# Deeper software pipeline over the edge batches: logits begun two batches ahead, scatter sums collected one batch late, and PSUM space reassigned to match

A Trainium2 kernel in Tile, reviewed for correctness before it was run.

## The reference

~~~python
import numpy as np
import jax
import jax.numpy as jnp
def _softmax(x, axis=-1):
    return jax.nn.softmax(x, axis=axis)
def _gelu(x):
    return jax.nn.gelu(x, approximate=True)
def _silu(x):
    return jax.nn.silu(x)
def _sigmoid(x):
    return jax.nn.sigmoid(x)
def _layernorm(x, axis=-1, eps=1e-05):
    m = jnp.mean(x, axis=axis, keepdims=True)
    v = jnp.var(x, axis=axis, keepdims=True)
    return (x - m) / jnp.sqrt(v + eps)
def _scatter_add(tgt, idx, src, axis=0):
    return tgt.at[idx].add(src)
def _segment_sum(src, seg, n):
    return jax.ops.segment_sum(src, seg, n)
kernel_name = 'mk_gnn_preln_d1_gnn_r8_49c34e'
def setup_inputs(seed: int=0):
    np.random.seed(seed)
    _w = jnp.asarray
    def _rec_inputs():
        import jax
        import jax.numpy as jnp
        _gk = jax.random.key(seed)
        x = -0.000202 + 1 * jax.random.normal(jax.random.fold_in(_gk, 1), (12500, 128), jnp.float32)
        _s = jax.random.randint(jax.random.fold_in(_gk, 2), (200000,), 0, 12500, jnp.int32)
        _d = jax.random.randint(jax.random.fold_in(_gk, 3), (200000,), 0, 12500, jnp.int32)
        _loop = jnp.arange(12500, dtype=jnp.int32)
        src = jnp.concatenate([_s, _d, _loop])
        dst = jnp.concatenate([_d, _s, _loop])
        _o = jnp.argsort(dst, stable=True)
        src = src[_o]
        dst = dst[_o]
        edge_attr_64 = 0.000155561 + 1.00019 * jax.random.normal(jax.random.fold_in(_gk, 11), (412500, 64), jnp.float32)
        return (x, src, dst, edge_attr_64)
    x, src, dst, edge_attr_64 = _rec_inputs()
    def _L0_gnn_setup():
        import jax, jax.numpy as jnp
        import numpy as np
        N_NODES, N_EDGES = (6250, 75000)
        NODE_DIM, EDGE_DIM = (128, 64)
        H, HD = (4, 32)
        key = jax.random.key(seed)
        k = jax.random.split(key, 6)
        node_features = jax.random.normal(k[0], (N_NODES, NODE_DIM), jnp.float32)
        edge_indices = jax.random.randint(k[1], (2, N_EDGES), 0, N_NODES, jnp.int32)
        edge_features = jax.random.normal(k[2], (N_EDGES, EDGE_DIM), jnp.float32)
        W_node = jax.random.normal(k[3], (H * HD, NODE_DIM), jnp.float32) / np.sqrt(NODE_DIM).astype(np.float32)
        W_edge = jax.random.normal(k[4], (H * HD, EDGE_DIM), jnp.float32) / np.sqrt(EDGE_DIM).astype(np.float32)
        a = jax.random.normal(k[5], (H, 3 * HD), jnp.float32)
        return {'node_features': node_features, 'edge_indices': edge_indices, 'edge_features': edge_features, 'W_node': W_node, 'W_edge': W_edge, 'a': a}
    _L0_gnn_all = _L0_gnn_setup()
    _L0_gnn_in = {k: v for k, v in _L0_gnn_all.items() if k in ('W_node', 'W_edge', 'a')}
    del _L0_gnn_all
    return {'x': x, 'src': src, 'dst': dst, 'edge_attr_64': edge_attr_64, 'L0_gnn_W_node': _L0_gnn_in['W_node'], 'L0_gnn_W_edge': _L0_gnn_in['W_edge'], 'L0_gnn_a': _L0_gnn_in['a']}
def reference(x, src, dst, edge_attr_64, L0_gnn_W_node, L0_gnn_W_edge, L0_gnn_a):
    import jax
    import jax.numpy as jnp
    def _L0_gnn_ref(node_features, edge_indices, edge_features, W_node, W_edge, a):
        import jax, jax.numpy as jnp
        import numpy as np
        N_NODES, N_EDGES = (6250, 75000)
        NODE_DIM, EDGE_DIM = (128, 64)
        H, HD = (4, 32)
        num_nodes = node_features.shape[0]
        num_edges = edge_indices.shape[1]
        h = (node_features @ W_node.T).reshape(num_nodes, H, HD)
        e = (edge_features @ W_edge.T).reshape(num_edges, H, HD)
        src, tgt = (edge_indices[0], edge_indices[1])
        h_src = h[src]
        h_tgt = h[tgt]
        att_in = jnp.concatenate([h_src, h_tgt, e], axis=-1)
        att = jnp.sum(att_in * a, axis=-1)
        att = jnp.where(att > 0, att, 0.2 * att)
        m = jnp.maximum(jax.ops.segment_max(att, tgt, num_segments=num_nodes), 0.0)
        ex = jnp.exp(att - m[tgt])
        ones = jnp.ones((num_edges,), node_features.dtype)
        deg = jax.ops.segment_sum(ones, tgt, num_segments=num_nodes)
        denom = jax.ops.segment_sum(ex, tgt, num_segments=num_nodes) + (num_edges - deg)[:, None] * jnp.exp(-m)
        w = ex / denom[tgt]
        h_prime = jax.ops.segment_sum(w[:, :, None] * h_src, tgt, num_segments=num_nodes)
        return h_prime.reshape(num_nodes, H * HD)
    edge_index = jnp.stack([src, dst])
    h = jnp.maximum(_layernorm(x, axis=-1), 0.0)
    x = x + _L0_gnn_ref(h, edge_index, edge_attr_64, L0_gnn_W_node, L0_gnn_W_edge, L0_gnn_a)
    return x
_drawn_inputs = setup_inputs
def setup_inputs(seed=0):
    import zlib
    import numpy as np
    out = dict(_drawn_inputs(seed))
    spreads = {}
    factors = {}
    for name, (base, spread) in spreads.items():
        noise = np.random.default_rng([zlib.crc32(name.encode()), seed]).standard_normal(out[name].shape)
        drawn = base * np.exp(spread * noise) if base else spread * noise
        out[name] = jnp.asarray(drawn.astype(out[name].dtype))
    for name, factor in factors.items():
        out[name] = (out[name] * factor).astype(out[name].dtype)
    return out
~~~

## The kernel before

This version passed the check below.

Parts that the change does not touch are left out, as marked.

~~~python
from contextlib import ExitStack
import concourse.bass as bass
import concourse.tile as tile
from concourse import mybir
from concourse.bass import ds
from concourse.masks import make_identity
from concourse._compat import with_exitstack
F32 = mybir.dt.float32
BF16 = mybir.dt.bfloat16
I32 = mybir.dt.int32
U8 = mybir.dt.uint8
AF = mybir.ActivationFunctionType
OP = mybir.AluOpType
AX = mybir.AxisListType
ENG = mybir.EngineType
P = 128
N = 12500
D = 128
E = 412500
K = 64
H = 4
HD = D // H
T = 7
CE = T * P
CT = 2 * T
NCH = -(-E // CE)
LAST = -(-(E - (NCH - 1) * CE) // P)
SB = 4
CB = 2 * SB - 1
NBT = -(-NCH // CB)
NSC = -(-((NBT + 1) * CB) // 2)
NC2 = NSC * 2
HALF = 4 * P
MB = 2
MC = MB * CB
W = 32
G = 4
RING = 3
NB = -(-N // P)
NQ = NB * (P // W)
GB = 7
XB = 9
XS = 3
R = 2 * SB * H
NQT = P // R
AW = HD + 3
HB = HD + 1
EROW = H * AW
ROW = EROW + H
SPLIT = 2 * AW
RUN = (G - 1) * ROW + SPLIT
BUF = max(CE, MC * 2 * AW, CB * H * AW)
BANKS = 2
BIG = 2.0**100
ROWSEMS = 8
WIDE = ROW * 4
LOGIT = EROW * 4
EPS = 1e-5
def tiles_of(c):
    return 0 if c >= NCH else T if c < NCH - 1 else LAST
def merges():
    pairs = [(b, b + MB - 1) for b in range(0, NBT - MB, MB)]
    return pairs + [(b, b) for b in range(len(pairs) * MB, NBT)]
def merge_of(b):
    return next((i, j) for i, j in merges() if i <= b <= j)
def chunks_of(first, last):
    return min((last + 1) * CB, NCH) - first * CB
def parts():
    got, b0 = [], 0
    for n in [GB] * 13 + [5, NB - 13 * GB - 5]:
# ... lines 71 to 91 left out
):
    nc = tc.nc
    NG = -(-NC2 // P)
    const = ctx.enter_context(tc.tile_pool(name="const", bufs=1))
    dram = ctx.enter_context(tc.tile_pool(name="dram", bufs=1, space=bass.MemoryType.DRAM))
    padded = dram.tile([NB * P + 1, ROW], F32, name="table")
    table = padded[:NB * P, :]
    table_b = padded.bitcast(U8).rearrange("n c -> (n c)")
    pens = dram.tile([NC2, CE + 1], F32, name="pens")
    ident = const.tile([P, P], F32, name="ident")
    make_identity(nc, ident)
    rsame = const.tile([P, W], F32, name="rsame")
    tsel = const.tile([P, P // W], F32, name="tsel")
    riota = const.tile([P, W], F32, name="riota")
    nc.gpsimd.iota(riota, pattern=[[1, W]], base=0, channel_multiplier=0,
                   allow_small_or_imprecise_dtypes=True)
    eps = const.tile([P, 1], F32, name="eps")
    nc.gpsimd.memset(eps, EPS)
    rcol = const.tile([P, 1], F32, name="rcol")
    floor = const.tile([P, NC2], F32, name="floor")
    acc = const.tile([P, NQ, AW], F32, name="acc")
    lastm = const.tile([P, NC2, 2], F32, name="lastm")
    new = const.tile([P, NC2], F32, name="new")
    nid = const.tile([P, NBT * 2], F32, name="nid")
    q0 = const.tile([1, NC2], I32, name="q0")
    least_b = const.tile([1, NC2], I32, name="least_b")
    wa3 = const.tile([P, SB, R], F32, name="wa3")
    ext = const.tile([P, NG, 2], F32, name="ext")
    base = const.tile([1, NC2], F32, name="base")
    bad = const.tile([1, NC2], F32, name="bad")
    left_row = bad[:, :NSC]
    logits = const.tile([P, T, R], F32, name="logits")
    nc.gpsimd.memset(logits, 0.0)
    pen_sb = const.tile([R, CE + 1], F32, name="pen_sb")
    nc.gpsimd.memset(pen_sb, 0.0)
    total = const.tile([1, 1], I32, name="total")
    twb = const.tile([P, 2, 2, R], F32, name="twb")
    nc.gpsimd.memset(twb, 0.0)
    gate = const.tile([P, 1], F32, name="gate")
    sums = [const.tile([W, 1], F32, name=f"sums{k}") for k in range(2)]
    carry_m = const.tile([P, 1], F32, name="carry_m")
    nc.gpsimd.memset(carry_m, 0.0)
    carry = const.tile([P, AW - 1], F32, name="carry")
    nc.gpsimd.memset(carry, 0.0)
    twb_sems = [tc.alloc_semaphore(f"twb{k}") for k in range(2)]
    twb_done = [0, 0]
    row_sems = [tc.alloc_semaphore(f"rows{k}") for k in range(ROWSEMS)]
    row_done = [0] * ROWSEMS
    indices = ctx.enter_context(tc.tile_pool(name="indices", bufs=3))
    def index(b):
        t = indices.tile([P, CB, 2, T], I32, name="ends")
        nc.sync.dma_start(t.rearrange("p q w t -> p (q w t)"), ends[:, b * CB * 2 * T:(b + 1) * CB * 2 * T])
        return t
    with (
        tc.manual_schedule(),
        tc.tile_pool(name="prep1", bufs=1) as p1,
        tc.tile_pool(name="prep2", bufs=2) as p2,
        tc.tile_pool(name="prep_ps", bufs=2, space=bass.MemoryType.PSUM) as pps,
    ):
        wn = p1.tile([P, D], F32, name="wn")
        nc.scalar.dma_start(wn, w_node)
        we = p1.tile([P, 2, K], F32, name="we")
        for s in range(2):
            nc.scalar.dma_start(we[:, s, :], w_edge)
        ac = p1.tile([P, 3], F32, name="ac")
        nc.scalar.dma_start(ac, a_col)
        first = p1.tile([P, 1], F32, name="first")
        nc.scalar.activation(first, eps, AF.Sqrt)
        pid = p1.tile([P, 1], I32, name="pid")
        nc.gpsimd.iota(pid, pattern=[[0, 1]], base=0, channel_multiplier=1)
        pr = p1.tile([P, 2], I32, name="pr")
        nc.vector.tensor_scalar(pr[:, 0:1], pid, W - 1, None, op0=OP.bitwise_and)
        nc.vector.tensor_scalar(pr[:, 1:2], pid, 5, None, op0=OP.arith_shift_right)
        prf = p1.tile([P, 2], F32, name="prf")
# ... lines 166 to 171 left out
        wall = p1.tile([P, ROW], F32, name="wall")
        nc.gpsimd.memset(wall, 0.0)
        rises, pens_sb = [], []
        def load_extents():
            for g in range(NG):
                n = min(P, NC2 - g * P)
                dch = p1.tile([P, CE], I32, name=f"dch{g}")
                nc.sync.dma_start(dch[:n, :], dstc[g * P:g * P + n, :])
                rise = p1.tile([P, CE - 1], I32, name=f"rise{g}")
                pen = p1.tile([P, CE + 1], F32, name=f"pen{g}")
# ... lines 182 to 196 left out
        def load_rows(b0, n):
# ... lines 198 to 200 left out
            s.x = p2.tile([P, XB, D], F32, name="xg", bufs=5)
# ... lines 202 to 207 left out
            s.stats = p2.tile([P, XB, 2, 3], F32, name="stats", bufs=5)
            s.units = []
            for i0 in range(0, n, XS):
                u = Rows()
                u.s, u.i0, u.m = s, i0, min(XS, n - i0)
                s.units.append(u)
            return s
        def measure(u):
            s = u.s
            for i in range(u.i0, u.i0 + u.m):
                nc.vector.bn_stats(s.stats[:, i, :, :].rearrange("p a b -> p (a b)"), s.x[:, i, :])
            if u is not s.units[-1]:
                return
            n = s.n
            tot = p2.tile([P, XB, 2], F32, name="tot", bufs=5)
            nc.vector.tensor_tensor(tot[:, :n, :], s.stats[:, :n, 0, 1:], s.stats[:, :n, 1, 1:], op=OP.add)
            dif = p2.tile([P, XB], F32, name="dif", bufs=5)
# ... lines 225 to 227 left out
            s.mean2, s.var = tot[:, :n, 0], dif[:, :n]
            measured.append(s)
        def root(s):
            n = s.n
            s.rstd = p2.tile([P, XB], F32, name="rstd", bufs=5)
            nc.scalar.activation(s.rstd[:, :n], s.var, AF.Sqrt, bias=eps, scale=1.0 / D)
            rooted.append(s)
        def deviate(s):
            n = s.n
            nc.vector.reciprocal(s.rstd[:, :n], s.rstd[:, :n])
            s.shift = p2.tile([P, XB], F32, name="shift", bufs=5)
            nc.vector.scalar_tensor_tensor(s.shift[:, :n], s.mean2, -0.5, s.rstd[:, :n], op0=OP.mult, op1=OP.mult)
        def normalize(u):
            s = u.s
            u.hn = p2.tile([P, XS, D], F32, name="hn", bufs=3)
            for i in range(u.m):
                k = slice(u.i0 + i, u.i0 + i + 1)
                if i == XS - 1 and u.i0 < 2 * XS:
                    nc.vector.tensor_scalar(u.hn[:, i, :], s.x[:, k, :].rearrange("p b d -> p (b d)"),
                                            s.rstd[:, k], s.shift[:, k], op0=OP.mult, op1=OP.add)
                else:
                    nc.scalar.activation(u.hn[:, i, :], s.x[:, k, :].rearrange("p b d -> p (b d)"), AF.Identity,
                                         scale=s.rstd[:, k], bias=s.shift[:, k])
        def turn(u):
            pt = pps.tile([P, XS, P], F32, name="pt")
# ... lines 253 to 255 left out
        def keep_turned(u):
            u.hT = p2.tile([P, XS, P], F32, name="hT", bufs=3)
            nc.vector.tensor_scalar(u.hT[:, :u.m, :], u.pt[:, :u.m, :], 0.0, None, op0=OP.max)
        def project(u):
            u.ph = pps.tile([P, XS, ROW], F32, name="ph")
            for i in range(u.m):
                nc.tensor.matmul(u.ph[:, i, :], u.hT[:, i, :], wall, start=True, stop=True)
        def keep_rows(u):
            s = u.s
            if u is s.units[0]:
                s.rows = p2.tile([P, XB, ROW], F32, name="rows")
            rows = s.rows[:, u.i0:u.i0 + u.m, :]
            nc.scalar.copy(rows, u.ph[:, :u.m, :])
            nc.gpsimd.memset(rows[:, :, :EROW].rearrange("p b (h k) -> p b h k", h=H)[:, :, :, HD:HD + 2], 1.0)
            return s if u is s.units[-1] else None
        def write(s):
            nc.scalar.dma_start(table[s.b0 * P:(s.b0 + s.n) * P, :].rearrange("(b p) c -> p b c", p=P),
                                s.rows[:, :s.n, :])
        starts = [sum(sizes[:i]) for i in range(len(sizes))]
        groups, units, measured, rooted = [], [], [], []
        def load_next():
            if len(groups) < len(sizes):
                s = load_rows(starts[len(groups)], sizes[len(groups)])
                groups.append(s)
                units.extend(s.units)
        for _ in range(5):
            load_next()
        ahead = 8
        for u in units[:ahead - 2]:
            measure(u)
            for s in rooted:
                deviate(s)
            rooted.clear()
            for s in measured:
                root(s)
            measured.clear()
        a_diag = p1.tile([P, 3, H], F32, name="a_diag")
        nc.vector.tensor_tensor(a_diag, ac[:, :, None].to_broadcast([P, 3, H]),
                                tsel[:, None, :].to_broadcast([P, 3, H]), op=OP.mult)
        pw = pps.tile([P, D], F32, name="pw", bufs=1)
# ... lines 296 to 298 left out
        pa = pps.tile([P, 2 * H], F32, name="pw", bufs=1)
        nc.tensor.matmul(pa, wn, a_diag[:, 0:2, :].rearrange("p j h -> p (j h)"), start=True, stop=True)
        nc.vector.tensor_copy(wall_h[:, :, AW - 1], pa[:, :H])
        nc.vector.tensor_copy(wall[:, EROW:], pa[:, H:])
        full = None
        k = -2
        while k < len(units):
            for s in rooted:
                deviate(s)
            rooted.clear()
            if 0 <= k:
                project(units[k])
            if k + 2 < len(units):
                normalize(units[k + 2])
            for s in measured:
                root(s)
            measured.clear()
            if full:
                write(full)
            if k + 2 < len(units):
                turn(units[k + 2])
                u = units[k + 2]
                if u is u.s.units[-1]:
                    load_next()
            full = keep_rows(units[k]) if 0 <= k else None
            if k + ahead < len(units):
                measure(units[k + ahead])
            if k + 2 < len(units):
                keep_turned(units[k + 2])
            if k == 4:
                early = [index(b) for b in range(2)]
                load_extents()
            k += 1
        write(full)
        nc.scalar.copy(acc.rearrange("p q d -> p (q d)"), carry_m.to_broadcast([P, NQ * AW]))
        pe = pps.tile([P, H], F32, name="pw", bufs=1)
# ... lines 335 to 341 left out
        pb = [pps.tile([P, NC2], F32, name=f"pb{k}", bufs=1) for k in range(2)]
# ... lines 343 to 347 left out
        low = p1.tile([P, NC2], F32, name="low")
        nc.vector.tensor_copy(low, pb[0])
        top = p1.tile([P, NC2], F32, name="top")
        nc.vector.tensor_tensor_scan(top, low, low, 0.0, op0=OP.max, op1=OP.max)
        off = p1.tile([P, NC2], F32, name="off")
# ... lines 353 to 357 left out
        bi = p1.tile([P, NC2], I32, name="bi")
        nc.vector.tensor_copy(bi, top)
        nc.vector.tensor_scalar(least_b, bi[0:1, :], float(WIDE), float(LOGIT), op0=OP.mult, op1=OP.add)
        bl = p1.tile([P, NC2], I32, name="bl")
        nc.vector.tensor_scalar(bl, bi, 5, None, op0=OP.arith_shift_right)
        nc.vector.tensor_copy(q0, bl[0:1, :])
        qn = p1.tile([P, NC2], F32, name="qn")
        nc.vector.tensor_copy(qn, bl)
        bm = p1.tile([P, NC2], F32, name="bm")
        nc.vector.tensor_scalar(bl, bi, W - 1, None, op0=OP.bitwise_and)
        nc.vector.tensor_copy(bm, bl)
        later = p1.tile([P, NC2], F32, name="later")
# ... lines 370 to 373 left out
        last = p1.tile([P, NC2], F32, name="last")
        nc.vector.memset(last, 1.0)
        nc.vector.tensor_copy(last[:, :NCH - 1], new[:, 1:NCH])
        nc.vector.tensor_scalar(new[:, 1:], new[:, 1:], -BIG, None, op0=OP.mult)
        nc.vector.tensor_tensor(lastm[:, :, 1], last, later, op=OP.mult)
        nc.vector.tensor_tensor(lastm[:, :, 0], last, lastm[:, :, 1], op=OP.subtract)
        for a in range(4):
            r = slice(a * W, (a + 1) * W)
            nc.vector.tensor_scalar(nid[r, :].rearrange("p (b k) -> p b k", k=2),
                                    top[r, 2 * a:2 * a + NBT * CB].rearrange("p (b q) -> p b q", q=CB)[:, :, 0:2], rcol[r, :],
                                    None, op0=OP.add)
    stack = ctx.enter_context(ExitStack())
    work = stack.enter_context(tc.tile_pool(name="work", bufs=1))
    rings = [stack.enter_context(tc.tile_pool(name=f"ring{k}", bufs=1)) for k in range(RING)]
    ps = stack.enter_context(tc.tile_pool(name="ps", bufs=1, space=bass.MemoryType.PSUM))
    bank = ps.tile([P, T * R + W + GB * 4 + NBT * 2], F32, name="exr")
    ex_ps = bank[:, :T * R].rearrange("p (t r) -> p t r", t=T)
    rows_ps = bank[:, T * R:T * R + W]
    em_ps = bank[:, T * R + W:T * R + W + GB * 4]
    nid_ps = bank[:, T * R + W + GB * 4:]
    nc.scalar.copy(rows_ps, riota)
    nc.scalar.copy(nid_ps, nid)
    hot = work.tile([P, T, CB, W], F32, name="hot")
    class Batch:
        pass
    def load(s):
        c0 = s.b * CB
        s.eft = work.tile([P, SB, CE], F32, name="eft")
        full = CB // 2
        nc.sync.dma_start(s.eft[:, :full, :], ef[c0 * K:c0 * K + full * P, :].rearrange("(j p) e -> p j e", p=P))
        nc.sync.dma_start(s.eft[:K, full, :], ef[c0 * K + full * P:(c0 + CB) * K, :])
        s.mem = work.tile([P, 2, CE], F32, name="mem")
        rows = dstc[c0:c0 + 2 * SB, :].rearrange("(a k) e -> a (k e)", k=2)
        nc.sync.dma_start(s.mem.bitcast(I32).rearrange("p k e -> p (k e)"),
                          rows[:, None, :].to_broadcast([4, W, 2 * CE]))
        _, at = nc.values_load_multi_w_load_instructions(
            least_b[0:1, c0:c0 + CB], engines=[ENG.SP], min_val=0, max_val=(NB * P - W) * WIDE + LOGIT,
            skip_runtime_bounds_check_because="a dst is at most N, and N + W at most NB * P")
        for i, v in enumerate(at):
            r = (i // 2) * W
            by_itself(nc.sync.dma_start(
                twb[r:r + W, s.b % 2, i % 2, i * H:(i + 1) * H].bitcast(U8),
                table_b[ds(v, W * WIDE)].rearrange("(r c) -> r c", c=WIDE)[:, :H * 4]),
                f"twb{s.b}", twb_sems, twb_done, s.b % 2)
        s.hs = rings[s.b % RING].tile([P, T * CB, ROW], F32, name="hs")
        s.tiles = []
        for t in range(T):
            for q in range(CB):
                if t < tiles_of(c0 + q):
                    s.tiles.append((t, q))
                else:
                    nc.vector.memset(s.hs[:, t * CB + q, :], 0.0)
    def gather(s, sums=None):
        if sums is not None:
            nc.gpsimd.tensor_copy(gate[:W, :], sums)
        for t, q in s.tiles:
            by_itself(nc.gpsimd.indirect_dma_start(
                out=s.hs[:, t * CB + q, :], out_offset=None, in_=table[:, :],
                in_offset=bass.IndirectOffsetOnAxis(ap=s.ends[:, q, 0, t:t + 1], axis=0)),
                f"rows{s.b}", row_sems, row_done, s.b % ROWSEMS)
    def by_itself(load, group, sems, done, k):
        load.then_inc(sems[k], 16)
        done[k] += 16
        tc.add_to_no_dep_group(group, load.ins)
        tc.no_tile_sem_insts.add(load.ins.name)
    def landed(engine, group, sems, done, k, *what):
        wait = engine.wait_ge(sems[k], done[k], synchronizes=[engine.lower_ap(w) for w in what])
        tc.declare_no_dep(wait.ins, group=group, reason="the semaphore counts these loads")
        tc.declare_fence(wait.ins, group=group)
    def load_pen(s):
        s.pen = pen_sb
        rows = pens[s.b * CB:(s.b + 1) * CB, :]
        nc.sync.dma_start(s.pen[:CB * H, :], rows[:, None, :].to_broadcast([CB, H, CE + 1]))
    def begin(s):
        for k in range(2):
            pair = 2 * s.b + k
            nc.vector.tensor_tensor(s.mem[:, k, :], s.mem[:, k, :].bitcast(I32),
                                    nid_ps[:, pair:pair + 1].to_broadcast([P, CE]), op=OP.is_equal)
        s.z = ps.tile([R, CE], F32, name="z")
        for part in (slice(0, HALF), slice(HALF, CE)):
            for j in range(SB):
                n = P if 2 * j + 1 < CB else K
                nc.tensor.matmul(s.z[:, part], wa3[:n, j, :], s.eft[:n, j, part], start=(j == 0), stop=False)
        landed(nc.tensor, f"twb{s.b}", twb_sems, twb_done, s.b % 2, twb[:, s.b % 2, :, :])
        for part in (slice(0, HALF), slice(HALF, CE)):
            for k in range(2):
                nc.tensor.matmul(s.z[:, part], twb[:, s.b % 2, k, :], s.mem[:, k, part], start=False,
                                 stop=(k == 1))
        dk = work.tile([P, CB * T], I32, name="dk")
        dst = s.ends[:, :, 1, :]
        nc.vector.tensor_scalar(dk.rearrange("p (q t) -> p q t", t=T), dst, W - 1, None, op0=OP.bitwise_and)
        key = work.tile([P, CB * T], F32, name="key")
# ... lines 466 to 473 left out
            nc.vector.tensor_tensor(hot[:, :, q0:q0 + n, :].rearrange("p t q r -> p q t r"),
                                    rows_ps[:, None, None, :].to_broadcast([P, n, T, W]),
                                    k[:, :, :, None].to_broadcast([P, n, T, W]), op=OP.is_equal)
    def weigh(s):
        landed(nc.vector, f"rows{s.b}", row_sems, row_done, s.b % ROWSEMS, s.hs[:, :, :], s.ends[:, :, :, :])
        zst = work.tile([P, T, R], F32, name="zst")
        own = s.hs[:, :, :EROW].rearrange("p (t q) (h k) -> p t q h k", t=T, h=H)[:, :, :, :, AW - 1]
        nc.vector.tensor_copy(logits[:, :, :CB * H].rearrange("p t (q h) -> p t q h", h=H), own)
        nc.vector.transpose(zst.rearrange("p t i -> p (t i)"), logits.rearrange("p t i -> p (t i)"))
        att = work.tile([P, BUF], F32, name="a")[:R, :CE]
        def grouped(what, g):
            return what.rearrange("r (t g i) -> r g t i", g=NQT, i=R)[:, g, :, :]
        for g in range(NQT):
            nc.vector.tensor_tensor(grouped(s.z, g), grouped(s.z, g), zst[g * R:(g + 1) * R, :, :], op=OP.add)
            nc.scalar.activation(grouped(att, g), grouped(s.z, g), AF.Identity, scale=0.2)
        nc.vector.tensor_tensor(s.z, s.z, att, op=OP.max)
        up = ps.tile([P, BANKS * 512], F32, name="up")[:R, :CE]
        nc.vector.tensor_tensor_scan(up, s.pen[:, :CE], s.z, 0.0, op0=OP.add, op1=OP.max)
        m = work.tile([P, BUF], F32, name="m")[:R, :CE]
        nc.vector.tensor_tensor_scan(m[:, ::-1], s.pen[:, CE:0:-1], up[:, ::-1], 0.0, op0=OP.add, op1=OP.max)
        nc.vector.tensor_tensor(att, s.z, m, op=OP.subtract)
        both = work.tile([P, 2, T, R], F32, name="both")
        for g in range(NQT):
            nc.scalar.activation(both[g * R:(g + 1) * R, 0, :, :], grouped(att, g), AF.Exp)
        for g in range(NQT):
            nc.vector.scalar_tensor_tensor(both[g * R:(g + 1) * R, 1, :, :], grouped(s.pen[:, 1:], g), -1.0 / BIG,
                                           grouped(m, g), op0=OP.mult, op1=OP.mult)
        nc.vector.transpose(ex_ps.rearrange("p t r -> p (t r)"), both[:, 0, :, :].rearrange("p t r -> p (t r)"))
        nc.vector.transpose(zst.rearrange("p t r -> p (t r)"), both[:, 1, :, :].rearrange("p t r -> p (t r)"))
        nc.vector.tensor_copy(own, zst[:, :, :CB * H].rearrange("p t (q h) -> p t q h", h=H))
    def scatter(s):
        by_chunk = s.hs[:, :, :EROW].rearrange("p (t q) k -> p q t k", q=CB)
        flat = s.hs.rearrange("p i c -> p (i c)")
        for g in range(2):
            for q in range(G * g, min(G * (g + 1), s.chunks)):
                rows = by_chunk[:, q, :, :].rearrange("p t (h k) -> p t h k", h=H)[:, :, :, :HB]
                nc.vector.tensor_tensor(
                    rows, rows, ex_ps[:, :, q * H:(q + 1) * H, None].to_broadcast([P, T, H, HB]), op=OP.mult)
            q0 = g * (G - 1)
            pa = ps.tile([P, RUN], F32, name="pa", bufs=2)
            for t in range(T):
                at = (t * CB + q0) * ROW + g * SPLIT
                nc.tensor.matmul(pa, hot[:, t, q0:q0 + G, :].rearrange("p q r -> p (q r)"), flat[:, at:at + RUN],
                                 start=(t == 0), stop=(t == T - 1))
            collect(s, g, pa)
    merged = {}
    def collect(s, g, pa):
        first, last = merge_of(s.b)
        if g == 1:
            nc.scalar.copy(sums[s.b % 2], pa[:W, 0:1])
        if s.b == first and g == 0:
            n = chunks_of(first, last)
            r = work.tile([P, AW * (MC + 1)], F32, name="r")
            merged["r"] = r[:, :AW * (n + 1)].rearrange("p (d c) -> p d c", d=AW)
        for q in range(g * (G - 1), min(g * (G - 1) + G, s.chunks)):
            at = 1 + (s.b - first) * CB + q
            row = (q - g * (G - 1)) * W
            for h in range(H):
                k = (q - g * (G - 1)) * ROW + h * AW - g * SPLIT
                if k < 0 or k + AW > RUN:
                    continue
                to = merged["r"][h * W:(h + 1) * W, :, at]
                if s.b == NBT - 1 and g == 1 and h % 2:
                    nc.vector.tensor_copy(to, pa[row:row + W, k:k + AW])
                else:
                    nc.scalar.copy(to, pa[row:row + W, k:k + AW])
    def merge(c0, n):
        r = merged["r"]
        flat = (AW - 1) * (n + 1)
        f = ps.tile([P, BANKS * 512], F32, name="up")[:, :flat].rearrange("p (d c) -> p d c", d=AW - 1)
        nc.vector.memset(f[:, :, 0], 0.0)
        m = r[:, AW - 1, 1:n + 1]
        run = work.tile([P, MC + 1], F32, name="run")
        nc.vector.tensor_copy(run[:, 0:1], carry_m)
        mc = work.tile([P, MC], F32, name="mc")
        nc.vector.tensor_scalar(mc[:, :n], m, 0.0, None, op0=OP.max)
        nc.vector.tensor_tensor_scan(run[:, 1:n + 1], new[:, c0:c0 + n], mc[:, :n], run[:, 0:1],
                                     op0=OP.add, op1=OP.max)
        nc.vector.tensor_copy(carry_m, run[:, n:n + 1])
        dif = work.tile([P, 2, MC], F32, name="dif")
        nc.vector.tensor_tensor(dif[:, 0, :n], run[:, 0:n], run[:, 1:n + 1], op=OP.subtract)
        nc.vector.tensor_tensor(dif[:, 0, :n], dif[:, 0, :n], new[:, c0:c0 + n], op=OP.add)
        nc.vector.tensor_tensor(dif[:, 1, :n], m, run[:, 1:n + 1], op=OP.subtract)
        nc.scalar.activation(f[:, :HD + 1, 1:n + 1], dif[:, 0, None, :n].to_broadcast([P, HD + 1, n]), AF.Exp)
        scale = work.tile([P, MC], F32, name="scale")
        nc.scalar.activation(scale[:, :n], dif[:, 1, :n], AF.Exp)
        nc.vector.tensor_scalar(f[:, HD + 1, 1:n + 1], new[:, c0:c0 + n], 1.0 / BIG, 1.0, op0=OP.mult, op1=OP.add)
        nc.vector.tensor_copy(r[:, :AW - 1, 0], carry)
        part = r[:, :HD + 1, 1:n + 1]
        nc.vector.tensor_tensor(part, part, scale[:, None, :n].to_broadcast([P, HD + 1, n]), op=OP.mult)
        val = work.tile([P, CE], F32, name="up")[:, :flat].rearrange("p (d c) -> p d c", d=AW - 1)
        nc.vector.tensor_tensor_scan(val.rearrange("p d c -> p (d c)"), f.rearrange("p d c -> p (d c)"),
                                     r[:, :AW - 1, :].rearrange("p d c -> p (d c)"), 0.0,
                                     op0=OP.mult, op1=OP.add)
        nc.vector.tensor_copy(carry, val[:, :, n])
        put = work.tile([P, BUF], F32, name="a")[:, :MC * 2 * AW].rearrange("p (c j d) -> p c j d", c=MC, j=2)
        here = ps.tile([P, MC, 2], F32, name="here")[:, :n, :]
        nc.vector.tensor_copy(here, lastm[:, c0:c0 + n, :])
        nc.vector.tensor_tensor(put[:, :n, :, AW - 1], here, run[:, 1:n + 1, None].to_broadcast([P, n, 2]),
                                op=OP.mult)
        for k in range(2):
            nc.vector.tensor_tensor(put[:, :n, k, :AW - 1], val[:, :, 1:n + 1].rearrange("p d c -> p c d"),
                                    here[:, :, k:k + 1].to_broadcast([P, n, AW - 1]), op=OP.mult)
        for i0 in range(0, n, CB):
            k = min(CB, n - i0)
            _, got = nc.values_load_multi_w_load_instructions(
                q0[0:1, c0 + i0:c0 + i0 + k], engines=[ENG.DVE], min_val=0, max_val=NQ - 2,
                skip_runtime_bounds_check_because="a dst is at most N, so its column is at most N // W")
            for i, v in enumerate(got):
                cols = acc[:, ds(v, 2), :]
                nc.vector.tensor_tensor(cols, cols, put[:, i0 + i, :, :], op=OP.add)
    def count_windows():
        nc.vector.memset(ext[:, :, 1], 0.0)
        for g in range(NG):
            n = min(P, NC2 - g * P)
            dch = work.tile([P, CE], I32, name="up")
            nc.sync.dma_start(dch[:n, :], dstc[g * P:g * P + n, :])
            nc.vector.tensor_reduce(ext[:n, g, 1:2], dch[:n, :], AX.X, OP.max)
        far = work.tile([P, NG], I32, name="far")
        nc.vector.tensor_tensor(far, ext[:, :, 1], ext[:, :, 0], op=OP.subtract)
        nc.vector.tensor_scalar(far, far, 5, None, op0=OP.arith_shift_right)
        more = work.tile([P, NG], F32, name="more")
        nc.vector.tensor_copy(more, far)
        row = ps.tile([1, NC2], F32, name="here")
        for g in range(NG):
            n = min(P, NC2 - g * P)
            nc.tensor.matmul(row[:, g * P:g * P + n], more[:n, g:g + 1], ident[:n, :n], start=True, stop=True)
        both = work.tile([1, NC2], F32, name="both")
        nc.vector.tensor_tensor(both, row, bad, op=OP.add)
        by_step = both.rearrange("p (s c) -> p s c", c=2)
        nc.vector.tensor_tensor(left_row, by_step[:, :, 0], by_step[:, :, 1], op=OP.max)
        sum_f = work.tile([1, 1], F32, name="sum_f")
        nc.vector.tensor_reduce(sum_f, left_row, AX.X, OP.add)
        need = work.tile([P, CE], F32, name="up")[0:1, :NC2]
        nc.vector.memset(need, 0.0)
        for b0, n, b in parts():
            c = (b + 1) * CB
            if c < NCH:
                nc.vector.memset(need[:, c:c + 1], float((b0 + n) * (P // W)))
        nc.vector.tensor_tensor(both, q0, need, op=OP.is_lt)
        more_f = work.tile([1, 1], F32, name="more_f")
# ... lines 615 to 617 left out
    def finish(pool, psum, tag, em, b0, n, by_act=False):
        q = slice(b0 * 4, (b0 + n) * 4)
        full = min(n, (N - b0 * P) // P)
        left = N - (b0 + full) * P
        xg = pool.tile([P, GB, D], F32, name="xg")
        nc.sync.dma_start(xg[:, :full, :], x[b0 * P:(b0 + full) * P, :].rearrange("(b p) d -> p b d", p=P))
        if full < n:
            nc.vector.memset(xg[:, full, :], 0.0)
            nc.sync.dma_start(xg[:left, full, :], x[(b0 + full) * P:N, :])
        em = em[:, :n * 4]
        nc.scalar.activation(em, acc[:, q, AW - 1], AF.Exp, scale=-1.0)
        rest = pool.tile([P, GB * 4], F32, name="rest")[:, :n * 4]
# ... lines 630 to 633 left out
        wgt = pool.tile([P, BUF], F32, name="a")[:, :GB * 4 * HD].rearrange("p (q d) -> p q d", d=HD)
# ... lines 635 to 637 left out
        po = psum.tile([P, 2, 512], F32, name=tag)[:, :, :2 * GB * HD].rearrange("p k (h b d) -> p k h b d", h=2, d=HD)
# ... lines 639 to 646 left out
        for k in range(2):
            cols = xg[:, :n, k * 2 * HD:(k + 1) * 2 * HD].rearrange("p b (h d) -> p h b d", d=HD)
            nc.vector.tensor_tensor(cols, po[:, k, :, :n, :], cols, op=OP.add)
        def store():
            nc.sync.dma_start(out[b0 * P:(b0 + full) * P, :].rearrange("(b p) d -> p b d", p=P), xg[:, :full, :])
            if full < n:
                nc.sync.dma_start(out[(b0 + full) * P:N, :], xg[:left, full, :])
        return store
    batches = {}
    def batch(b):
        if b not in batches:
            s = batches[b] = Batch()
            s.b = b
            s.chunks = min(CB, NCH - b * CB)
        return batches[b]
    stores = []
    with tc.manual_schedule():
        for b in range(-1, NBT):
            if b == -1:
                for k in range(2):
                    batch(k).ends = early[k]
                load_pen(batch(0))
            elif b + 2 < NBT:
                batch(b + 2).ends = index(b + 2)
            if b + 1 < NBT:
                load(batch(b + 1))
                gather(batch(b + 1), sums[b % 2] if b >= 2 else None)
            if b >= 0:
                s = batch(b)
                weigh(s)
                if b + 1 < NBT:
                    load_pen(batch(b + 1))
                for store in stores:
                    store()
                stores.clear()
                scatter(s)
            if b + 1 < NBT:
                begin(batch(b + 1))
            if b >= 0:
                first, last = merge_of(b)
                if b == last:
                    merge(first * CB, chunks_of(first, last))
                del batches[b]
            if b == 3:
                count_windows()
            for b0, n, behind in parts():
                if behind == b:
                    stores.append(finish(work, ps, "up", em_ps, b0, n, b + 2 < NBT))
        for store in stores:
            store()
    stack.close()
    stack = ctx.enter_context(ExitStack())
    work = stack.enter_context(tc.tile_pool(name="rest", bufs=1))
    ps = stack.enter_context(tc.tile_pool(name="rest_ps", bufs=1, space=bass.MemoryType.PSUM))
    down = work.tile([1, NSC], F32, name="down")
    nc.gpsimd.iota(down, pattern=[[-1, NSC]], base=NSC, channel_multiplier=0,
                   allow_small_or_imprecise_dtypes=True)
    def window():
        neg_big = work.tile([P, 1], F32, name="neg_big")
        nc.vector.memset(neg_big, -BIG)
        ones = work.tile([1, P], F32, name="ones")
        nc.vector.memset(ones, 1.0)
        rsum = work.tile([P, P // W, W], F32, name="rsum")
        nc.vector.tensor_copy(rsum, rsame[:, None, :].to_broadcast([P, P // W, W]))
        tn = work.tile([P, NB, H], F32, name="tn")
        nc.sync.dma_start(tn, table[:, EROW:].rearrange("(b p) h -> p b h", p=P))
        tq = work.tile([P, NQ], F32, name="tq")
        for s in range(P // W):
            ptn = ps.tile([P, NB], F32, name="pz")
# ... lines 716 to 720 left out
        hit = work.tile([1, NSC], F32, name="hit")
        nc.vector.scalar_tensor_tensor(hit, left_row, 0.0, down, op0=OP.is_gt, op1=OP.mult)
        first = work.tile([1, 1], F32, name="first")
        nc.vector.tensor_reduce(first, hit, AX.X, OP.max)
        sel = work.tile([1, NSC], F32, name="sel")
        nc.vector.tensor_scalar(sel, down, first, None, op0=OP.is_equal)
        got = work.tile([1, 3], F32, name="got")
        rows = [base.rearrange("p (s c) -> p s c", c=2)[:, :, c] for c in range(2)]
        for i, row in enumerate([left_row] + rows):
            nc.vector.tensor_tensor(hit, sel, row, op=OP.mult)
            nc.vector.tensor_reduce(got[:, i:i + 1], hit, AX.X, OP.add)
        nc.vector.tensor_tensor(left_row, left_row, sel, op=OP.subtract)
        start = work.tile([1, 2], F32, name="start")
        nc.vector.scalar_tensor_tensor(start, got[:, 0:1].to_broadcast([1, 2]), float(W), got[:, 1:3],
                                       op0=OP.mult, op1=OP.add)
        none = work.tile([1, 1], F32, name="none")
        nc.vector.tensor_scalar(none, first, 0.0, 1e6, op0=OP.is_equal, op1=OP.mult)
        nc.vector.tensor_scalar(start, start, none, None, op0=OP.add)
        vals = work.tile([1, 3], I32, name="vals")
        nc.vector.tensor_scalar(first, first, -1.0, float(NSC), op0=OP.mult, op1=OP.add)
        nc.vector.tensor_scalar(vals[:, 0:1], first, float(NSC - 1), None, op0=OP.min)
        low = work.tile([1, 2], F32, name="low")
        nc.vector.tensor_scalar(low, start, float(W * (NQ - 2)), 0.0, op0=OP.min, op1=OP.max)
# ... lines 744 to 748 left out
        eft = work.tile([P, CE], F32, name="eft")
        nc.sync.dma_start(eft, ef.rearrange("(s p) e -> s p e", p=P)[ds(sc, 1), :, :].rearrange("o p e -> p (o e)"))
        by_step = ends.rearrange("p (s c w t) -> p s c w t", c=2, w=2, t=T)
        src_w = work.tile([P, CT], I32, name="src_w")
        dw = work.tile([P, CT], I32, name="dst_w")
# ... lines 754 to 756 left out
        hs = work.tile([P, CT, ROW], F32, name="hs")
# ... lines 758 to 762 left out
        pst = ps.tile([P, 2], F32, name="pz")
        nc.tensor.matmul(pst, ones, start, start=True, stop=True)
        stc = work.tile([P, 2], F32, name="stc")
        nc.vector.tensor_copy(stc, pst)
        rel = work.tile([P, 2, T], F32, name="rel")
        nc.vector.tensor_tensor(rel, dw.rearrange("p (c t) -> p c t", c=2),
                                stc[:, :, None].to_broadcast([P, 2, T]), op=OP.subtract)
        far = work.tile([P, 2, T], F32, name="far")
# ... lines 771 to 774 left out
        key_w = work.tile([P, CT], F32, name="key_w")
        nc.vector.tensor_tensor(key_w, far.rearrange("p c t -> p (c t)"), dw, op=OP.add)
        sti = work.tile([P, 2], I32, name="sti")
        nc.vector.tensor_copy(sti, stc)
        nc.vector.tensor_scalar(sti, sti, W - 1, None, op0=OP.bitwise_and)
        rem = work.tile([P, 2], F32, name="rem")
        nc.vector.tensor_copy(rem, sti)
        mask = work.tile([P, 2, 2], F32, name="mask")
        nc.vector.tensor_scalar(mask[:, :, 0], rem, rcol, None, op0=OP.is_le)
        nc.vector.tensor_scalar(mask[:, :, 1], rem, rcol, None, op0=OP.is_gt)
        hmask = work.tile([P, 2, H, 2], F32, name="hmask")
        nc.vector.tensor_tensor(hmask, mask[:, :, None, :].to_broadcast([P, 2, H, 2]),
                                tsel[:, None, :, None].to_broadcast([P, 2, H, 2]), op=OP.mult)
        hot = work.tile([P, CT, W], F32, name="hot")
        nc.vector.tensor_tensor(hot, riota[:, None, :].to_broadcast([P, CT, W]),
                                key_w[:, :, None].to_broadcast([P, CT, W]), op=OP.is_equal)
        pen = work.tile([P, CT, W], F32, name="pen")
        nc.scalar.activation(pen, hot, AF.Identity, scale=BIG, bias=neg_big)
        pz = ps.tile([P, CE], F32, name="pz2")
        for part in (slice(0, HALF), slice(HALF, CE)):
            nc.tensor.matmul(pz[:W, part], wa3[:, 0, :], eft[:, part], start=True, stop=True)
        ze = work.tile([W, CE], F32, name="ze")
        nc.vector.tensor_copy(ze, pz[:W, :])
        pzt = ps.tile([P, T, W], F32, name="pz")
        for t in range(T):
            nc.tensor.transpose(pzt[:, t, :], ze[:, t * P:(t + 1) * P], ident[:W, :W])
        z = work.tile([P, CT, H], F32, name="z")
# ... lines 802 to 806 left out
        pt = ps.tile([P, 4, P], F32, name="pt")
# ... lines 808 to 810 left out
        hot_t = work.tile([P, 4, P], F32, name="hot_t")
        nc.scalar.copy(hot_t, pt)
        fade = work.tile([P, 2, 2], F32, name="fade")
        d = work.tile([P, 2, 2, H, 2], F32, name="d")
        for c in range(2):
            g = work.tile([P, T, H, W], F32, name="g")
# ... lines 817 to 819 left out
            pg = ps.tile([P, T * P], F32, name="pg")
            for i in range(T):
                nc.tensor.transpose(pg[:, i * P:(i + 1) * P], g[:, i, :, :].rearrange("p h r -> p (h r)"), ident)
            zmax = work.tile([P, 1], F32, name="zmax")
# ... lines 824 to 826 left out
            u = work.tile([P, 2], F32, name="u")
            nc.vector.scalar_tensor_tensor(u, tt, zmax, mask[:, c, :], op0=OP.add, op1=OP.mult)
            tm = work.tile([P, 2, 2], F32, name="tm")
# ... lines 830 to 836 left out
        dr = work.tile([P, 2, 2 * H], F32, name="dr")
        nc.vector.tensor_reduce(dr, d.rearrange("p c k h j -> p c (k h) j"), AX.X, OP.add)
        pe = ps.tile([P, CT + 2, 2 * H], F32, name="pe")
# ... lines 840 to 842 left out
        bd = work.tile([P, 2, 4, 2 * H], F32, name="bd")
        nc.vector.tensor_tensor(bd, ptm[:, :, None, :].to_broadcast([P, 2, 4, 2 * H]),
                                tsel[:, None, :, None].to_broadcast([P, 2, 4, 2 * H]), op=OP.mult)
        for i, (c, f, w, u) in enumerate(groups):
            end = groups[i + 1][1] if i + 1 < len(groups) and groups[i + 1][0] == c else T
            nc.tensor.matmul(pe[:, c * T + f:c * T + end, :].rearrange("p t k -> p (t k)"),
                             hot_t[:w * W, i, :], bd[:w * W, c, :end - f, :].rearrange("p t k -> p (t k)"),
                             start=True, stop=True)
        att = work.tile([P, CT, H], F32, name="att")
# ... lines 852 to 857 left out
        pa = ps.tile([P, 2, H * AW], F32, name="pa")
        pas = work.tile([P, 2, H * AW], F32, name="pas")
        t2 = ps.tile([P, 2, AW], F32, name="pt")
        for c in range(2):
# ... lines 862 to 864 left out
            for i in range(T):
                k = i % 4
                nc.tensor.matmul(pa[k * W:(k + 1) * W, c, :], hot[:, c * T + i, :],
                                 hs[:, c * T + i, :EROW],
                                 start=(i < 4), stop=(i + 4 >= T), tile_position=(0, k * W))
        nc.scalar.copy(pas, pa)
        for h in range(H):
            nc.tensor.matmul(t2[h * W:(h + 1) * W, :, :], rsame, pas[:, :, h * AW:(h + 1) * AW],
                             start=True, stop=True, tile_position=(0, h * W))
        for c in range(2):
            cols = acc[:, ds(q[c], 2), :AW - 1]
            t3 = work.tile([P, 2, AW - 1], F32, name="t3")
# ... lines 877 to 881 left out
        rest = work.tile([1, 1], F32, name="left")
        nc.vector.tensor_reduce(rest, left_row, AX.X, OP.max)
        done = work.tile([1, 1], I32, name="done")
        nc.vector.tensor_scalar(done, rest, 0.0, None, op0=OP.is_le)
        rounds = nc.values_load(done[0:1, 0:1], min_val=0, max_val=1)
        with tc.For_i(0, rounds, 1):
            for b0 in range(0, NB, GB):
                finish(work, ps, "pg", ps.tile([P, GB * 4], F32, name="pz"), b0, min(GB, NB - b0))()
# ... lines 890 to 892 left out
def kernel(x, src, dst, edge_attr_64, L0_gnn_W_node, L0_gnn_W_edge, L0_gnn_a):
# ... lines 894 to 915 left out
    args = [nc.dram_tensor(f"in_{k}", v.shape, mybir.dt.from_np(v.dtype), kind="ExternalInput").ap()
            for k, v in arrays.items()]
    args.append(nc.dram_tensor("out_0", (N, D), F32, kind="ExternalOutput").ap())
# ... lines 919 to 923 left out
~~~

## The change

The batch loop is reordered so that the TensorE work for edge logits (`begin`) runs two batches ahead, in a two-quadrant `z_ps`. ScalarE copies the scatter sums of batch b-1 out of PSUM inside `weigh(b)`. A third `pa` buffer keeps those sums alive for longer, and the `here` scratch moves into the shared `exr` bank to pay for it. Merging and finishing a batch move into `close`, which runs one iteration later, so VectorE, ScalarE and TensorE wait less on each other.

~~~diff
--- before.py
+++ after.py
@@ -385,13 +385,15 @@
     stack = ctx.enter_context(ExitStack())
     work = stack.enter_context(tc.tile_pool(name="work", bufs=1))
     rings = [stack.enter_context(tc.tile_pool(name=f"ring{k}", bufs=1)) for k in range(RING)]
     ps = stack.enter_context(tc.tile_pool(name="ps", bufs=1, space=bass.MemoryType.PSUM))
-    bank = ps.tile([P, T * R + W + GB * 4 + NBT * 2], F32, name="exr")
+    bank = ps.tile([P, T * R + W + GB * 4 + NBT * 2 + MC * 2], F32, name="exr")
     ex_ps = bank[:, :T * R].rearrange("p (t r) -> p t r", t=T)
     rows_ps = bank[:, T * R:T * R + W]
     em_ps = bank[:, T * R + W:T * R + W + GB * 4]
-    nid_ps = bank[:, T * R + W + GB * 4:]
+    nid_ps = bank[:, T * R + W + GB * 4:T * R + W + GB * 4 + NBT * 2]
+    here_ps = bank[:, T * R + W + GB * 4 + NBT * 2:].rearrange("p (c j) -> p c j", j=2)
+    z_ps = ps.tile([2 * R, CE], F32, name="z")
     nc.scalar.copy(rows_ps, riota)
     nc.scalar.copy(nid_ps, nid)
     hot = work.tile([P, T, CB, W], F32, name="hot")
     class Batch:
@@ -414,17 +416,17 @@
             by_itself(nc.sync.dma_start(
                 twb[r:r + W, s.b % 2, i % 2, i * H:(i + 1) * H].bitcast(U8),
                 table_b[ds(v, W * WIDE)].rearrange("(r c) -> r c", c=WIDE)[:, :H * 4]),
                 f"twb{s.b}", twb_sems, twb_done, s.b % 2)
+    def gather(s, sums=None):
         s.hs = rings[s.b % RING].tile([P, T * CB, ROW], F32, name="hs")
         s.tiles = []
         for t in range(T):
             for q in range(CB):
-                if t < tiles_of(c0 + q):
+                if t < tiles_of(s.b * CB + q):
                     s.tiles.append((t, q))
                 else:
                     nc.vector.memset(s.hs[:, t * CB + q, :], 0.0)
-    def gather(s, sums=None):
         if sums is not None:
             nc.gpsimd.tensor_copy(gate[:W, :], sums)
         for t, q in s.tiles:
             by_itself(nc.gpsimd.indirect_dma_start(
@@ -448,9 +450,9 @@
         for k in range(2):
             pair = 2 * s.b + k
             nc.vector.tensor_tensor(s.mem[:, k, :], s.mem[:, k, :].bitcast(I32),
                                     nid_ps[:, pair:pair + 1].to_broadcast([P, CE]), op=OP.is_equal)
-        s.z = ps.tile([R, CE], F32, name="z")
+        s.z = z_ps[s.b % 2 * R:(s.b % 2 + 1) * R, :]
         for part in (slice(0, HALF), slice(HALF, CE)):
             for j in range(SB):
                 n = P if 2 * j + 1 < CB else K
                 nc.tensor.matmul(s.z[:, part], wa3[:n, j, :], s.eft[:n, j, part], start=(j == 0), stop=False)
@@ -458,8 +460,9 @@
         for part in (slice(0, HALF), slice(HALF, CE)):
             for k in range(2):
                 nc.tensor.matmul(s.z[:, part], twb[:, s.b % 2, k, :], s.mem[:, k, part], start=False,
                                  stop=(k == 1))
+    def mark(s):
         dk = work.tile([P, CB * T], I32, name="dk")
         dst = s.ends[:, :, 1, :]
         nc.vector.tensor_scalar(dk.rearrange("p (q t) -> p q t", t=T), dst, W - 1, None, op0=OP.bitwise_and)
         key = work.tile([P, CB * T], F32, name="key")
@@ -473,9 +476,9 @@
             k = key[:, q0 * T:(q0 + n) * T].rearrange("p (q t) -> p q t", t=T)
             nc.vector.tensor_tensor(hot[:, :, q0:q0 + n, :].rearrange("p t q r -> p q t r"),
                                     rows_ps[:, None, None, :].to_broadcast([P, n, T, W]),
                                     k[:, :, :, None].to_broadcast([P, n, T, W]), op=OP.is_equal)
-    def weigh(s):
+    def weigh(s, before):
         landed(nc.vector, f"rows{s.b}", row_sems, row_done, s.b % ROWSEMS, s.hs[:, :, :], s.ends[:, :, :, :])
         zst = work.tile([P, T, R], F32, name="zst")
         own = s.hs[:, :, :EROW].rearrange("p (t q) (h k) -> p t q h k", t=T, h=H)[:, :, :, :, AW - 1]
         nc.vector.tensor_copy(logits[:, :, :CB * H].rearrange("p t (q h) -> p t q h", h=H), own)
@@ -486,16 +489,20 @@
         for g in range(NQT):
             nc.vector.tensor_tensor(grouped(s.z, g), grouped(s.z, g), zst[g * R:(g + 1) * R, :, :], op=OP.add)
             nc.scalar.activation(grouped(att, g), grouped(s.z, g), AF.Identity, scale=0.2)
         nc.vector.tensor_tensor(s.z, s.z, att, op=OP.max)
+        if before:
+            collect(before, 0)
         up = ps.tile([P, BANKS * 512], F32, name="up")[:R, :CE]
         nc.vector.tensor_tensor_scan(up, s.pen[:, :CE], s.z, 0.0, op0=OP.add, op1=OP.max)
         m = work.tile([P, BUF], F32, name="m")[:R, :CE]
         nc.vector.tensor_tensor_scan(m[:, ::-1], s.pen[:, CE:0:-1], up[:, ::-1], 0.0, op0=OP.add, op1=OP.max)
         nc.vector.tensor_tensor(att, s.z, m, op=OP.subtract)
         both = work.tile([P, 2, T, R], F32, name="both")
         for g in range(NQT):
             nc.scalar.activation(both[g * R:(g + 1) * R, 0, :, :], grouped(att, g), AF.Exp)
+        if before:
+            collect(before, 1)
         for g in range(NQT):
             nc.vector.scalar_tensor_tensor(both[g * R:(g + 1) * R, 1, :, :], grouped(s.pen[:, 1:], g), -1.0 / BIG,
                                            grouped(m, g), op0=OP.mult, op1=OP.mult)
         nc.vector.transpose(ex_ps.rearrange("p t r -> p (t r)"), both[:, 0, :, :].rearrange("p t r -> p (t r)"))
@@ -503,22 +510,24 @@
         nc.vector.tensor_copy(own, zst[:, :, :CB * H].rearrange("p t (q h) -> p t q h", h=H))
     def scatter(s):
         by_chunk = s.hs[:, :, :EROW].rearrange("p (t q) k -> p q t k", q=CB)
         flat = s.hs.rearrange("p i c -> p (i c)")
+        s.sums = []
         for g in range(2):
             for q in range(G * g, min(G * (g + 1), s.chunks)):
                 rows = by_chunk[:, q, :, :].rearrange("p t (h k) -> p t h k", h=H)[:, :, :, :HB]
                 nc.vector.tensor_tensor(
                     rows, rows, ex_ps[:, :, q * H:(q + 1) * H, None].to_broadcast([P, T, H, HB]), op=OP.mult)
             q0 = g * (G - 1)
-            pa = ps.tile([P, RUN], F32, name="pa", bufs=2)
+            pa = ps.tile([P, RUN], F32, name="pa", bufs=3)
+            s.sums.append(pa)
             for t in range(T):
                 at = (t * CB + q0) * ROW + g * SPLIT
                 nc.tensor.matmul(pa, hot[:, t, q0:q0 + G, :].rearrange("p q r -> p (q r)"), flat[:, at:at + RUN],
                                  start=(t == 0), stop=(t == T - 1))
-            collect(s, g, pa)
     merged = {}
-    def collect(s, g, pa):
+    def collect(s, g):
+        pa = s.sums[g]
         first, last = merge_of(s.b)
         if g == 1:
             nc.scalar.copy(sums[s.b % 2], pa[:W, 0:1])
         if s.b == first and g == 0:
@@ -566,9 +575,9 @@
                                      r[:, :AW - 1, :].rearrange("p d c -> p (d c)"), 0.0,
                                      op0=OP.mult, op1=OP.add)
         nc.vector.tensor_copy(carry, val[:, :, n])
         put = work.tile([P, BUF], F32, name="a")[:, :MC * 2 * AW].rearrange("p (c j d) -> p c j d", c=MC, j=2)
-        here = ps.tile([P, MC, 2], F32, name="here")[:, :n, :]
+        here = here_ps[:, :n, :]
         nc.vector.tensor_copy(here, lastm[:, c0:c0 + n, :])
         nc.vector.tensor_tensor(put[:, :n, :, AW - 1], here, run[:, 1:n + 1, None].to_broadcast([P, n, 2]),
                                 op=OP.mult)
         for k in range(2):
@@ -593,9 +602,9 @@
         nc.vector.tensor_tensor(far, ext[:, :, 1], ext[:, :, 0], op=OP.subtract)
         nc.vector.tensor_scalar(far, far, 5, None, op0=OP.arith_shift_right)
         more = work.tile([P, NG], F32, name="more")
         nc.vector.tensor_copy(more, far)
-        row = ps.tile([1, NC2], F32, name="here")
+        row = ps.tile([P, BANKS * 512], F32, name="up")[:1, :NC2]
         for g in range(NG):
             n = min(P, NC2 - g * P)
             nc.tensor.matmul(row[:, g * P:g * P + n], more[:n, g:g + 1], ident[:n, :n], start=True, stop=True)
         both = work.tile([1, NC2], F32, name="both")
@@ -659,40 +668,53 @@
             s.b = b
             s.chunks = min(CB, NCH - b * CB)
         return batches[b]
     stores = []
+    def close(s, now):
+        first, last = merge_of(s.b)
+        if s.b != last:
+            return
+        merge(first * CB, chunks_of(first, last))
+        for b0, n, behind in parts():
+            if behind == last:
+                stores.append(finish(work, ps, "up", em_ps, b0, n, now + 2 < NBT))
     with tc.manual_schedule():
-        for b in range(-1, NBT):
-            if b == -1:
-                for k in range(2):
-                    batch(k).ends = early[k]
-                load_pen(batch(0))
-            elif b + 2 < NBT:
+        for k in range(2):
+            batch(k).ends = early[k]
+        load_pen(batch(0))
+        for k in range(2):
+            load(batch(k))
+            if k == 0:
+                gather(batch(k))
+            begin(batch(k))
+        for b in range(NBT):
+            s = batch(b)
+            before = batches.pop(b - 1, None)
+            if b + 2 < NBT:
                 batch(b + 2).ends = index(b + 2)
             if b + 1 < NBT:
-                load(batch(b + 1))
                 gather(batch(b + 1), sums[b % 2] if b >= 2 else None)
-            if b >= 0:
-                s = batch(b)
-                weigh(s)
-                if b + 1 < NBT:
-                    load_pen(batch(b + 1))
-                for store in stores:
-                    store()
-                stores.clear()
-                scatter(s)
+            else:
+                mark(s)
+            weigh(s, before)
             if b + 1 < NBT:
-                begin(batch(b + 1))
-            if b >= 0:
-                first, last = merge_of(b)
-                if b == last:
-                    merge(first * CB, chunks_of(first, last))
-                del batches[b]
+                load_pen(batch(b + 1))
+                mark(s)
+            for store in stores:
+                store()
+            stores.clear()
+            scatter(s)
+            if b + 2 < NBT:
+                load(batch(b + 2))
+            if before:
+                close(before, b)
+            if b + 2 < NBT:
+                begin(batch(b + 2))
             if b == 3:
                 count_windows()
-            for b0, n, behind in parts():
-                if behind == b:
-                    stores.append(finish(work, ps, "up", em_ps, b0, n, b + 2 < NBT))
+        for g in range(2):
+            collect(s, g)
+        close(s, NBT)
         for store in stores:
             store()
     stack.close()
     stack = ctx.enter_context(ExitStack())
~~~

## The check

The check is the build for the chip, then a run in the instruction-level simulator with its race detector on. The run must end, and the outputs must be finite and agree with the reference within bounds. The ways it can end:

A. it passes
B. a data race: two accesses to the same memory (SBUF, PSUM or DRAM) that nothing orders, a PSUM bank conflict among them
C. a semaphore race: a wait that different increments can meet, or an increment or clear that is not ordered with a wait and can change what the wait sees
D. deadlock or hang: instructions wait on each other for ever, whether the build finds the cycle, the simulator stops, or the run times out
E. NaN or inf turns up in an output or on the way
F. wrong values: finite, but they differ from the reference by more than the check allows
G. a read of memory that was never written or still holds another tile's data, or an access out of bounds
H. the build refuses the kernel: no space, an operand or instruction that the hardware rules do not allow, or a check of the builder such as low-precision accumulation
I. the chip stops the program with an error

## The review, before the run

**PSUM space.** `exr` holds 224 + 32 + 28 + 132 + 28 = 444 floats, which is one bank. `z` takes two banks, `up` two, and `pa` three at 502 floats each. The total is 8 of 8, so it fits. `row` in `count_windows` ends at column 470, inside the first bank of `up`.

**z.** Even batches use partitions 0–31 and odd batches 32–63. `start=(j == 0)` clears only the bank and quadrant being written, so the other batch's finished sums survive. `begin(b+2)` reuses the quadrant that `weigh(b)` has finished with. TensorE and VectorE accesses to the shared banks lie in one tile, so their order is tracked. The matmul into partition 32 names no `tile_position`, while the `window` code does. This is a small builder risk if the column is not inferred from the output.

**twb.** `load(b+2)` overwrites the half that `begin(b)` read two iterations earlier. Each load adds 7·16 = 112. `begin` waits for the running count of its own parity right after its own load. This is safe.

**hs ring and gate.** `gather(b+1)` reuses the ring slot of b-2. `sums[b%2]` was written by `collect(b-2, 1)` inside `weigh(b-1)`, so the gate still stands for the right scatter.

**ends.** Three slots hold b, b+1 and b+2. `mark(b-1)` ran before `index(b+2)`. This is safe.

**eft, mem, hot, pen.** Each is rewritten only after its last reader in code order.

**pa and r.** `collect(b-1, 0/1)` precedes `scatter(b)`, so two sums are live and three slots are enough. A new `r` appears only after the merge of the previous pair, for the single merges of 64 and 65 too.

**xg and the delayed stores: least trust.** `finish` allocates `xg = pool.tile([P, GB, D], F32, name="xg")` in `work`, which has `bufs=1`. It returns a closure whose output DMA still has to read that tile. The old tile is released only after that store, so a store must come before the next `finish`.

`merges()` gives the pairs (0,1) to (62,63), then the singles (64,64) and (65,65). The node parts are 13 of 7 tiles, then 5, then 2.
- The 5-tile part ends at node 12288, near edge 405504, which is chunk 452 in batch 64.
- Batch 64 ends at edge 407680, so `behind` is 64 for this part.
- The last part is behind 65.
- The lines that compute `behind` are not shown. But if both parts were behind 65, the old code would have met the same slot conflict, and it passed.

In the old order, finish(64) ran at b = 64, its store ran during b = 65, and finish(65) followed.

In the new order everything closes one iteration later:
- At b = 65, `for store in stores` runs before `close(before, b)`.
- `close(64)` then appends the store of the 5-tile part.
- The loop ends, and `collect` and `close(s, NBT)` follow at once.
- That second `close` calls `finish` again, and it writes a new `xg` with `nc.sync.dma_start(xg[:, :full, :], ...)`.
- Only after that does the final `for store in stores` run.

The second `xg` therefore needs the single slot. That slot is freed by the first part's store, which stands later in the order fixed by `tc.manual_schedule()`. Both DMAs are on the sync queue, so the load waits for a store queued behind it. This is a cycle over slots, which the build finds.

Earlier parts are about 4.7 batches apart. Parts behind 63 and 64 would also be separated, by the store loop at b = 65. Only the 64/65 pair collides.

**close and parts.** `close` finishes only parts whose `behind` ends a merge. Any other value would already have been wrong before.

**Numerics.** The formulas are unchanged.

Chances: A 13%, B 3%, C 1%, D 72%, E 1%, F 2%, G 2%, H 5%, I 1%.

Forecast: D

## The result

The version deadlocked.

~~~text
DeadlockException: Deadlock detected!
Tile xg_22847 (needed by I-22848, InstDMACopy from kernel.py::632) is waiting for a slot of tag 'xg' (without tag= or offset=, a tile's tag is its name) of pool 'work' (bufs=1); all of that tag's slots are held by xg_22747.
If the tiles on a line above must be live at the same time, raise bufs= for their tag or give some of them another tag.
  line 941, in kernel: with tile.TileContext(nc) as tc:
~~~

## The repair

A later version passed the same check. Against the failing version:

~~~diff
--- before.py
+++ after.py
@@ -707,18 +707,21 @@
                 load(batch(b + 2))
             if before:
                 close(before, b)
             if b + 2 < NBT:
                 begin(batch(b + 2))
             if b == 3:
                 count_windows()
         for g in range(2):
             collect(s, g)
+        for store in stores:
+            store()
+        stores.clear()
         close(s, NBT)
         for store in stores:
             store()
     stack.close()
     stack = ctx.enter_context(ExitStack())
     work = stack.enter_context(tc.tile_pool(name="rest", bufs=1))
     ps = stack.enter_context(tc.tile_pool(name="rest_ps", bufs=1, space=bass.MemoryType.PSUM))
     down = work.tile([1, NSC], F32, name="down")
     nc.gpsimd.iota(down, pattern=[[-1, NSC]], base=NSC, channel_multiplier=0,
~~~

## Why

**Counts.** `NB` is 98, so `parts()` yields thirteen node parts of 7 tiles, one of 5 and one of 2. `NCH` is 461 and `NBT` is 66. `merges()` gives the pairs (0,1) to (62,63), then (64,64) and (65,65). Batches 64 and 65 therefore each close a merge alone.

**The buffer.** `finish` allocates `xg = pool.tile([P, GB, D], F32, name="xg")` in `work`, which has `bufs=1`. It returns `store`, whose DMA reads that tile later. A tile gives up its slot only after all its accesses, so each store must come before the first write of the next `xg`.

**The old order.** In trip 64, `finish` ran for a part behind batch 64. Trip 65 emptied `stores` after `weigh(s)`. Only then did the end of trip 65 call `finish` for the part behind 65. One store loop stood between the two.

**The new order.** Closing now lags by one trip:
1. In trip 65, the loop `for store in stores` and `stores.clear()` run first.
2. `close(before, b)` then closes batch 64. Its `finish` takes the `xg` slot, and `close` appends the returned store, which has not been issued.
3. The loop ends. `collect` runs twice, then `close(s, NBT)` closes batch 65.
4. That second `finish` starts with `nc.sync.dma_start(xg[:, :full, :], ...)`, the first write of a new `xg`.
5. The final `for store in stores` comes after that.

**Waiter and holder.** In code order the holder's tile `xg_22747` comes first, then the waiter `I-22848`, an `InstDMACopy` that needs `xg_22847`. The holder's releasing store comes last. The waiter needs the slot, the slot needs that store, and the store stands behind the waiter in the order kept under `tc.manual_schedule()`. The tool reports this for tag 'xg' of pool 'work' (bufs=1) as `TileContext` is left, so the build fails and nothing is simulated.

**What the repair shows.** It adds three lines between the last `collect` and `close(s, NBT)`: `for store in stores:`, `store()` and `stores.clear()`. The pending store is now issued before the second `xg` is written, so the slot can be released. `stores.clear()` keeps the final loop from issuing the same store again. This cures the cycle: the needed order, store then load, now exists in the code. `bufs` is untouched and no check is silenced.

The repair also settles which parts collide, although the lines that compute `behind` are left out. Had both parts shared one `behind`, both `finish` calls would sit inside one `close`, and a store loop between two closes could not part them. One part is therefore behind 64 and the other behind 65.

Nothing else changed, and the repaired version passed. The two-quadrant `z_ps`, `here_ps` in the `exr` bank, `pa` with `bufs=3`, `row` moved to the `up` tag, and the split of `begin` and `mark` have nothing to do with the failure.

Raising `bufs` for `xg`, which the tool also suggests, is not run. Whether `work` has SBUF space for a second `xg` is not shown. What the early store costs in time is not shown either.

## On a chip

The build stops before any program exists, so nothing reaches a chip. By the code, the fault is not only formal: a load sent ahead of the pending store would overwrite output rows that were not yet written out, while a load that waited for that store would block it, since both are issued from `nc.sync`. The Trainium skill's page on debugging hangs names an unsatisfiable set of waits as a usual cause of a hang; neither case was run.

## The review in hindsight

The review was right in letter and in place. The deciding step was to list `finish`, the store loop and the next `finish` for the last two batches in both orders. It found that at b = 65 "`for store in stores` runs before `close(before, b)`", so no store loop separates `close(64)` from `close(s, NBT)`.

Its argument that the parts could not share one `behind`, because "the old code would have met the same slot conflict, and it passed", holds. The repair confirms it independently.

One line claims more than was known: for `behind` values that do not end a merge, "Any other value would already have been wrong before". The lines that compute `behind` are left out, so this was an assumption. The repaired run bears out that every part is finished, so no harm came of it. The doubt about the matmul output at partition 32 also proved unfounded, since those lines are unchanged in the passing version.

## What to carry to other kernels

When a function returns a closure that will read its tile later, the tile's slot stays held until the read that the closure issues has finished. After moving such calls by a trip, write out allocate, deferred use and next allocate for the first trips, the last trips and the code after the loop. A drain that sits in the loop body does not cover two calls that fall between its last run and the end. In a `bufs=1` pool, put the drain directly before each call that may take the slot again.
